# A change to a kernel

A Trainium2 kernel in raw Bass. Each change is traced through the code before it is run; then its result is given, and at the end why.

## The inputs

From the reference program:

~~~python
kernel_name = 'mk_seq_postln_d1_jaxref_r4_92e410'
~~~

The reference program's inputs, by name, type and shape:

~~~text
L0_attn_inputs: float32 [4, 2048, 256]
L0_attn_Wq: float32 [256, 256]
L0_attn_bq: float32 [256]
L0_attn_Wk: float32 [256, 256]
L0_attn_bk: float32 [256]
L0_attn_Wv: float32 [256, 256]
L0_attn_bv: float32 [256]
L0_attn_Wo: float32 [256, 256]
L0_attn_bo: float32 [256]
L0_ffn_w_gate: float32 [704, 256]
L0_ffn_w_up: float32 [704, 256]
L0_ffn_w_down: float32 [256, 704]
~~~

## The kernel

This version passes the check below. Parts that the changes do not touch are left out, as marked.

~~~python
import numpy as np
import concourse.bass as bass
from concourse import mybir
from contextlib import ExitStack
B, S, E = 4, 2048, 256
H, D = 16, 16
F = 704
TOK = B * S
P = 128
HG = 4
NG = H // HG
UNITS = B * NG
QC = 512
STEPS = UNITS * (S // QC)
KT = S // P
PARTS = 3
BIAS_ROWS = 2 * PARTS
# ... lines 18 to 21 left out
CHUNK = 512
CHUNKS = TOK // CHUNK
TILES = TOK // P
EPS = 1e-5
FP4_TIE = 1.0 - 2.0 ** -23
EXP_BITS = 0x7F800000
# ... lines 28 to 33 left out
def ring_order():
    order = []
    for g in range(KT):
        if g == CTX_GROUP:
            order.append(("ctx", 0))
        if g == MAXT_GROUP:
            order.append(("maxt", 0))
        order += [("score", HG * g + h) for h in range(HG)]
    return order
RING = ring_order()
# ... lines 44 to 78 stand in the diff
    with ExitStack() as ctx:
        sb = lambda n, s, d=f32: ctx.enter_context(nc.sbuf_tensor(n, s, d))
        sem = lambda n: ctx.enter_context(nc.semaphore(n))
        w = {n: sb(f"w{n}", [P, 2, E]) for n in "qkv"}
        bias = {n: sb(f"bias_{n}", [P, 2]) for n in "qk"}
        biasq4 = sb("biasq4", [P, 2])
        bv = sb("bv_all", [P, E])
        xT = [sb(f"xT{j}", [P, 2, CHUNK]) for j in range(2)]
        full = {n: sb(f"full_{n}", [P, 2, CHUNK]) for n in "qk"}
        rest = {n: sb(f"rest_{n}", [P, 2, CHUNK]) for n in "qk"}
# ... lines 89 to 95 stand in the diff
        wloaded, ffnw_loaded = sem("wloaded"), sem("ffnw_loaded")
        x_loaded = [sem(f"x_loaded{j}") for j in range(2)]
        proj = {n: sem(f"proj_{n}_done") for n in "qkv"}
        full_done = {n: sem(f"full_{n}_done") for n in "qk"}
        hi = {n: sem(f"hi_{n}_done") for n in "qk"}
        resid = {n: sem(f"resid_{n}_done") for n in "qk"}
        mid = {n: sem(f"mid_{n}_done") for n in "qk"}
        lo = {n: sem(f"lo_{n}_done") for n in "qk"}
        stored = {n: [sem(f"stored_{n}{j}") for j in range(2)] for n in "qk"}
        v_done = sem("v_done")
        bias_done = sem("bias_done")
        q_sems = [sem(f"wquant{i}") for i in range(8)]
# ... lines 108 to 126 stand in the diff
                for n in "qkv":
                    sp.dma_start(w[n][:], io[f"w{n}"].rearrange("(k p) n -> p k n", p=P)).then_inc(wloaded, 16)
                for n in "qk":
                    sp.dma_start(bias[n][:], io[f"b{n}"].rearrange("(m p) -> p m", p=P),
                                 allow_slow_non_contiguous=True).then_inc(wloaded, 16)
                xv = io["xT"].rearrange("(k p) t -> p k t", p=P)
                for j in range(2):
# ... lines 134 to 140 stand in the diff
                sp.dma_start(keep["ident"][:], io["ident"]).then_inc(ffnw_loaded, 16)
                sp.dma_start(keep["ident16"][:], io["ident16"]).then_inc(ffnw_loaded, 16)
                def chunk(v, j, last):
                    if not last:
                        sp.wait_ge(proj["v"], 2 * v + j + 1)
                        sp.dma_start(xT[j][:], xv[:, :, bass.ds((2 * v + j + 2) * CHUNK, CHUNK)]).then_inc(x_loaded[j], 16)
                    for n in "qk":
                        sp.wait_ge(lo[n], 2 * v + j + 1)
                        for m in range(2):
                            for g in range(2):
                                u = (v // 2) * NG + 2 * m + g
                                col = ((v % 2) * 2 + j) * CHUNK
                                sp.dma_start(
                                    dst[n][bass.ds(u, 1), :, :, bass.ds(col, CHUNK)].rearrange("u p r t -> r (u p) t"),
                                    parts[n][j][64 * g:64 * g + 64, :, m, :]).then_inc(stored[n][j], 16)
                with sp.Fori(0, CHUNKS // 2 - 1) as v:
                    for j in range(2):
                        chunk(v, j, False)
                for j in range(2):
                    chunk(CHUNKS // 2 - 1, j, True)
                for n in "qk":
                    for j in range(2):
                        sp.wait_ge(stored[n][j], STORES * (CHUNKS // 2))
            @block.tensor
            def _(pe):
                pe.wait_ge(wloaded, 6 * 16)
                def chunk(v, j, first):
                    c = 2 * v + j
                    pe.wait_ge(x_loaded[j], 16 * v + 16)
                    for n in "qk":
                        if not (first and j == 0):
                            pe.wait_ge(full_done[n], 2 * c)
                        for m in range(2):
                            for k in range(2):
                                mm = nc.tensor.matmul(bank[n][:, m * CHUNK:(m + 1) * CHUNK],
                                                      w[n][:, k, m * P:(m + 1) * P], xT[j][:, k, :],
                                                      start=k == 0, stop=k == 1)
                        mm.then_inc(proj[n], 1)
                    if not (first and j == 0):
                        pe.wait_ge(v_done, c)
                    for t in range(CHUNK // P):
                        for k in range(2):
                            mm = nc.tensor.matmul(bank["v"][:, t * E:(t + 1) * E], xT[j][:, k, t * P:(t + 1) * P],
                                                  w["v"][:, k, :], start=k == 0, stop=k == 1)
                    mm.then_inc(proj["v"], 1)
                for j in range(2):
                    chunk(0, j, True)
# ... lines 188 to 195 stand in the diff
                        mm = nc.tensor.transpose(tbank[0:cols, n % 2, i * rows:(i + 1) * rows], a, keep["ident"][0:rows, 0:rows])
                    mm.then_inc(wt_done, 1)
            @block.scalar
            def _(act):
                act.wait_ge(wloaded, 6 * 16)
                nc.scalar.mul(biasq4[:], bias["q"][:], 0.25).then_inc(bias_done, 1)
                act.wait_ge(bias_done, 1)
                use = {"q": (biasq4, 0.25), "k": (bias["k"], 1.0)}
                def chunk(v, j, first):
                    c = 2 * v + j
                    for n in "qk":
                        act.wait_ge(proj[n], c + 1)
                        if not (first and j == 0):
                            act.wait_ge(resid[n], c)
                            act.wait_ge(hi[n], c)
                        for m in range(2):
                            nc.scalar.activation(full[n][:, m, :], bank[n][:, m * CHUNK:(m + 1) * CHUNK], ACT.Identity,
                                                 bias=use[n][0][:, m:m + 1], scale=use[n][1]).then_inc(full_done[n], 1)
                        act.wait_ge(full_done[n], 2 * c + 2)
                        if not first:
                            act.wait_ge(stored[n][j], STORES * v)
                        nc.scalar.copy(parts[n][j][:, 0], full[n][:]).then_inc(hi[n], 1)
                    for n in "qk":
                        act.wait_ge(resid[n], c + 1)
                        nc.scalar.copy(parts[n][j][:, 1], rest[n][:]).then_inc(mid[n], 1)
                for j in range(2):
                    chunk(0, j, True)
# ... lines 223 to 229 stand in the diff
                        a = a.rearrange("p (c n) -> p c n", n=rows)
                    nc.scalar.copy(out, a).then_inc(wt_evac, 1)
            @block.vector
            def _(dve):
                dve.wait_ge(wloaded, 6 * 16)
                def chunk(v, j, first):
                    c = 2 * v + j
                    for n in "qk":
                        dve.wait_ge(hi[n], c + 1)
                        if not (first and j == 0):
                            dve.wait_ge(lo[n], c)
                        nc.vector.tensor_tensor(rest[n][:], full[n][:], parts[n][j][:, 0], ALU.subtract).then_inc(resid[n], 1)
                    dve.wait_ge(proj["v"], c + 1)
                    nc.vector.tensor_tensor(keep["v"][:, bass.ds(c * 4, 4), :],
                                            bank["v"][:].rearrange("p (t e) -> p t e", e=E),
                                            bv[:].unsqueeze(1).to_broadcast([P, 4, E]), ALU.add).then_inc(v_done, 1)
# ... lines 246 to 266 stand in the diff
    QT = QC // P
    with ExitStack() as ctx:
        sb = lambda n, s, d=f32: ctx.enter_context(nc.sbuf_tensor(n, s, d))
        ps = lambda n, s: ctx.enter_context(nc.psum_tensor(n, s, f32))
        sem = lambda n: ctx.enter_context(nc.semaphore(n))
# ... lines 272 to 301 left out
        def after(it, j):
            return (it, 1) if j == 0 else (it + 1, 0)
        LAST = STEPS // 2 - 1
        def registers(eng, name, n):
            return [eng.alloc_register(f"{name}{i}") for i in range(n)]
        def held(eng, reg, value, most):
            if isinstance(value, int):
                return value
            eng.reg_mov(reg, value)
            return eng.snap(reg, min_val=0, max_val=most)
        def over_steps(eng, body):
            for j in range(2):
                body(0, j, j == 0, False)
            with eng.Fori(1, LAST) as it:
# ... lines 316 to 319 left out
        with nc.Block() as block:
            @block.sync
            def _(sp):
                for par in range(2):
                    sp.dma_start(kst[6 * D:K_ALL, par * ROW:(par + 1) * ROW], io["krows"]).then_inc(loaded, 16)
                def load(u, par):
                    at = par * ROW
                    qsrc = scratch["q"][bass.ds(u, 1)].rearrange("u p (d h) t -> (u p d) (h t)", h=HG)
                    ksrc = scratch["k"][bass.ds(u, 1)].rearrange("u p (d h) t -> (u p d) (h t)", h=HG)
                    row = 0
                    for n in (3, 2, 1):
                        sp.dma_start(qst[row:row + n * D, bass.ds(at, ROW)], qsrc[0:n * D, :]).then_inc(loaded, 16)
                        row += n * D
                    sp.dma_start(qst[row:row + BIAS_ROWS, bass.ds(at, ROW)],
                                 io["qrows"][bass.ds(u % NG, 1)].rearrange("g r t -> (g r) t")).then_inc(loaded, 16)
                    row = 0
                    for part, n in enumerate((3, 2, 1)):
                        for _ in range(n):
                            sp.dma_start(kst[row:row + D, bass.ds(at, ROW)],
                                         ksrc[part * D:(part + 1) * D, :]).then_inc(loaded, 16)
                            row += D
                def store_max(it, j):
                    sp.wait_ge(m_evac, 2 * it + j + 1)
                    dst = qst[K_MAX:K_ALL, :].rearrange("r (a h t) -> r a h t", a=2, h=HG)
                    dst = dst[:, bass.ds(unit(it) % 2, 1), :, bass.ds(((it % 2) * 2 + j) * QC, QC)]
                    sp.dma_start(dst.rearrange("r a h t -> r (a h) t"), mrows[:, :]).then_inc(m_rows, 16)
                cdst = scratch["ctx"].rearrange("(b c t p) (g e) -> b c g p t e", b=B, c=S // QC, p=P, g=NG)
                def store_ctx(it, j):
                    sp.wait_ge(ctx_norm, 2 * it + j + 1)
                    d = cdst[bass.ds(unit(it) // NG, 1), bass.ds((it % 2) * 2 + j, 1), bass.ds(unit(it) % NG, 1)]
                    sp.dma_start(d.rearrange("b c g p t e -> p (b c g t) e"), ctxn[:]).then_inc(ctx_stored, 16)
                load(0, 0)
                store_max(0, 0)
                def four_steps(u, first, last):
                    if not last:
                        if not first:
                            sp.wait_ge(score, 4 * TICKS * u)
                        load(u + 1, (u + 1) % 2)
                    for i in range(4):
                        it, j = 2 * u + i // 2, i % 2
                        if not (first and i == 0):
                            store_ctx(*((it, 0) if j else (it - 1, 1)))
                        if not (last and i == 3):
                            store_max(*after(it, j))
                four_steps(0, True, False)
                with sp.Fori(1, UNITS - 1) as u:
# ... lines 366 to 368 left out
                sp.wait_ge(ctx_stored, 16 * STEPS)
            @block.gpsimd
            def _(pool):
# ... lines 372 to 375 left out
                def copy(it, j):
                    nc.gpsimd.tensor_tensor(vb[j][:, :, :, D:D + 1], ones[:], ones[:], ALU.mult).then_inc(ones_ready, 1)
                    u = unit(it)
                    src = keep["v"][:, bass.ds((u // NG) * KT, KT), bass.ds((u % NG) * (HG * D), HG * D)]
                    nc.gpsimd.tensor_copy(vb[j][:, :, :, 0:D], src.rearrange("p t (h d) -> p t h d", h=HG)).then_inc(v_ready, 1)
# ... lines 381 to 387 left out
            def _(pe):
                def max_slot(b, kb, n):
                    qt, h, half = n // (2 * HG), n // 2 % HG, n % 2
                    kb = kb + (h * S + half * 1024)
                    for i in range(2):
                        mm = nc.tensor.matmul(mbank[n % 2][:, i * 512:(i + 1) * 512],
                                              qst[0:K_MAX, bass.ds(b + (h * S + qt * P), P)],
                                              kst[0:K_MAX, bass.ds(kb + i * 512, 512)], start=True, stop=True)
                    mm.then_inc(mscore, 1)
                def max_transposes(step, bank):
                    pe.wait_ge(m_lo, step + 1)
                    out = ring[bank][:].bitcast(bf16)
                    for t in range(QT):
                        mm = nc.tensor.transpose(out[0:2 * HG, t * P:(t + 1) * P],
                                                 mparts[:, t].rearrange("p a h -> p (a h)"), keep["ident16"][:])
                    mm.then_inc(m_tr, 1)
                def pv_group(exps, step, j, g):
# ... lines 405 to 408 left out
                    for h in range(HG):
                        mm = nc.tensor.matmul(pvbank[32 * h:32 * h + 32, :], vb[j][:, g, h, :],
                                              probs[:, (HG * g + h) % (2 * HG), :], start=g == 0, stop=g == KT - 1)
                    mm.then_inc(pv, 1)
# ... lines 413 to 436 left out
                def step_body(it, j, first, last):
# ... lines 438 to 454 left out
                    for g in range(KT):
                        if g == CTX_GROUP and not first:
# ... lines 457 to 459 left out
                            for t in range(QT):
                                mm = nc.tensor.transpose(ring[n % 3][:, t * P:(t + 1) * P],
                                                         ctxT[:, t * P:(t + 1) * P], keep["ident"][:])
                            mm.then_inc(ctx_tr, 1)
# ... lines 464 to 469 left out
                        for h in range(HG):
# ... lines 471 to 477 left out
                            if h % 2 == 0:
# ... lines 479 to 482 left out
                                elif slot >= SLOTS and not no_second:
                                    pe.wait_ge(mslot, slots_done + (SLOTS + slot - 1))
                                    max_slot(queries2, keys2, slot - SLOTS)
                        if g:
                            if g == 1 and not first:
                                pe.wait_ge(ctx_copied, step)
                            pv_group(exps, step, j, g - 1)
                        elif not first:
# ... lines 491 to 497 left out
                for t in range(QT):
                    mm = nc.tensor.transpose(ring[n % 3][:, t * P:(t + 1) * P], ctxT[:, t * P:(t + 1) * P], keep["ident"][:])
                mm.then_inc(ctx_tr, 1)
            @block.scalar
            def _(act):
                def evacuate_max(step):
                    act.wait_ge(m_tr, step + 1)
                    nc.scalar.copy(mrows[:], ring[RING_AT["maxt", 0] % 3][:].bitcast(bf16)[0:2 * HG, 0:QC]).then_inc(m_evac, 1)
                def copy_ctx(step):
                    act.wait_ge(pv, KT * (step + 1))
                    nc.scalar.copy(ctxT[:], pvbank[:]).then_inc(ctx_copied, 1)
                evacuate_max(0)
                regs = registers(act, "act_base", 3)
                def step_body(it, j, first, last):
                    step = held(act, regs[0], 2 * it + j, STEPS)
                    scores = held(act, regs[1], TICKS * (2 * it + j), TICKS * STEPS)
                    groups = held(act, regs[2], KT * (2 * it + j), KT * STEPS)
                    act.get_value_cache().nocache = True
                    for t in range(TICKS):
                        g = t // HG
                        if t % HG == 0 and not (first and g < 2):
                            act.wait_ge(pv, groups + (g - 1))
                        if t == HG and not first:
# ... lines 521 to 530 left out
            def _(dve):
                def reduce_slot(slots, n):
                    dve.wait_ge(mscore, slots + (n + 1))
                    nc.vector.tensor_reduce(smax[:, n:n + 1], mbank[n % 2][:], axis=AX.X, op=ALU.max).then_inc(mslot, 1)
                def finish_max(slots, step):
# ... lines 536 to 538 left out
                    nc.vector.tensor_reduce(negm[:].rearrange("p t h -> p (t h)"), smax[:].rearrange("p (n a) -> p n a", a=2),
                                            axis=AX.X, op=ALU.max, negate=True).then_inc(m_neg, 1)
# ... lines 541 to 543 left out
                    nc.vector.tensor_tensor(mparts[:, :, 1, :], negm[:], mparts[:, :, 0, :], ALU.subtract).then_inc(m_lo, 1)
                def norm_ctx(step, first_store):
# ... lines 546 to 549 left out
                    nc.vector.reciprocal(rden[:], a[:, :, :, D]).then_inc(ctx_rden, 1)
                    dve.wait_ge(ctx_rden, step + 1)
                    nc.vector.tensor_tensor(ctxn[:].rearrange("p t (h d) -> p t h d", h=HG), a[:, :, :, 0:D],
                                            rden[:].unsqueeze(3).to_broadcast([P, QT, HG, D]), ALU.mult).then_inc(ctx_norm, 1)
# ... lines 554 to 560 left out
                def step_body(it, j, first, last):
# ... lines 562 to 567 left out
                    for n in range(EARLY, SLOTS):
                        if n == at and not first:
# ... lines 570 to 578 left out
def ffn_block(nc, io, keep, scratch):
    ACT, ALU, AX = mybir.ActivationFunctionType, mybir.AluOpType, mybir.AxisListType
    f32 = fp32()
    NB1, NB2 = E // 16, F // 16
    HT = 6
    with ExitStack() as ctx:
        sb = lambda n, s, d=f32: ctx.enter_context(nc.sbuf_tensor(n, s, d))
        ps = lambda n, s: ctx.enter_context(nc.psum_tensor(n, s, f32))
        sem = lambda n: ctx.enter_context(nc.semaphore(n))
        wo = sb("wo", [P, 2, E])
        bo = sb("bo_all", [P, E])
        mhalf = sb("minus_half", [P, 1])
        eps = sb("eps", [P, 1])
# ... lines 592 to 598 stand in the diff
        mv = [sb(f"mean_var{i}", [P, 2]) for i in range(2)]
        ve = [sb(f"var_eps{i}", [P, 1]) for i in range(2)]
        rstd = [sb(f"rstd{i}", [P, 1]) for i in range(2)]
        q1, t1, am1, sc1, rs1 = sb("q1", [P, E]), sb("t1", [P, E]), sb("am1", [P, NB1]), sb("sc1", [P, NB1]), sb("rs1", [P, NB1])
        q2, t2, am2, sc2, rs2 = sb("q2", [P, F]), sb("t2", [P, F]), sb("am2", [P, NB2]), sb("sc2", [P, NB2]), sb("rs2", [P, NB2])
        xq, hq = sb("xq", [P, E]), sb("hq", [P, F])
# ... lines 605 to 611 stand in the diff
        s = {n: sem(f"f_{n}") for n in names}
        s_q1 = [sem(f"f_q1_{i}") for i in range(8)]
        s_q2 = [sem(f"f_q2_{i}") for i in range(8)]
        in_loaded = [sem(f"f_in{i}") for i in range(4)]
        out_stored = [sem(f"f_out{i}") for i in range(2)]
# ... lines 617 to 628 stand in the diff
            n = 4 * v2 + j2
            if isinstance(v, int) and not 0 <= n < TILES:
                return None
            return n, v2, j2
        def positive(n):
            return not isinstance(n, int) or n > 0
        with nc.Block() as block:
            @block.sync
            def _(sp):
                sp.dma_start(wo[:], io["wo"].rearrange("(k p) n -> p k n", p=P)).then_inc(const, 16)
                sp.dma_start(bo[:], io["bo"].partition_broadcast(P)).then_inc(const, 16)
                def load(t):
                    n, v2, j2 = t
                    for dst, src in ((cx, scratch["ctx"]), (xn, io["x"])):
                        sp.dma_start(dst[:, j2, :], src[bass.ds(n * P, P), :]).then_inc(in_loaded[j2], 16)
# ... lines 644 to 650 stand in the diff
                        load(ahead)
                    if done:
                        n, v2, j2 = done
                        sp.wait_ge(s["out_done"], n + 1)
                        sp.dma_start(io["out"][bass.ds(n * P, P), :], ot[:, j2 % 2, :]).then_inc(out_stored[j2 % 2], 16)
                over_tiles(sp, body)
                for i in range(2):
                    sp.wait_ge(out_stored[i], 16 * (TILES // 2))
            @block.gpsimd
# ... lines 660 to 667 stand in the diff
                    pool.wait_ge(s[f"ve{i + 1}"], n + 1)
                    nc.gpsimd.tensor_tensor(rstd[i][:], ve[i][:], mhalf[:], ALU.pow).then_inc(s[f"rstd{i + 1}"], 1)
                def scale(out, q, sc, nb):
                    return nc.gpsimd.tensor_tensor(out[:].rearrange("p (b w) -> p b w", w=16), q[:].rearrange("p (b w) -> p b w", w=16),
                                                   sc[:].unsqueeze(2).to_broadcast([P, nb, 16]), ALU.mult)
# ... lines 673 to 680 stand in the diff
                        if positive(n):
                            pool.wait_ge(s["y1"], n)
                        nc.gpsimd.tensor_tensor(xb[:], xn[:, j2, :], bo[:], ALU.add).then_inc(s["xb_done"], 1)
                    if t := tile(v, j, 0):
                        pool.wait_ge(s_q1[7], t[0] + 1)
# ... lines 686 to 692 stand in the diff
                        scale(hq, q2, sc2, NB2).then_inc(s["hq_done"], 1)
                over_tiles(pool, body)
            @block.tensor
            def _(pe):
# ... lines 697 to 737 stand in the diff
                        mm.then_inc(s["hb_tr"], 1)
                    if t := tile(v, j, 1):
                        n = t[0]
                        pe.wait_ge(s["cT_done"], n + 1)
                        if positive(n):
                            pe.wait_ge(s["y1"], n)
# ... lines 744 to 750 stand in the diff
                        if positive(n):
                            pe.wait_ge(s["z1"], n)
                        for k in range(HT):
                            w = min(P, F - k * P)
# ... lines 755 to 787 stand in the diff
                    if here:
                        n = here[0]
# ... lines 790 to 830 stand in the diff
    scratch = {
        "q": nc.dram_tensor("q_parts", (UNITS, PARTS, D * HG, S), bf16, kind="Internal").ap(),
        "k": nc.dram_tensor("k_parts", (UNITS, PARTS, D * HG, S), bf16, kind="Internal").ap(),
        "ctx": nc.dram_tensor("context", (TOK, E), f32, kind="Internal").ap(),
    }
    with ExitStack() as ctx:
        sb = lambda n, s, d=f32: ctx.enter_context(nc.sbuf_tensor(n, s, d))
        keep = {"ident": sb("ident", [P, P]), "ident16": sb("ident16", [P, P], bf16),
                "gu": sb("gate_up_T", [P, 2, 2, F]), "down": sb("down_T", [P, 6, E])}
        with ExitStack() as vctx:
            keep["v"] = vctx.enter_context(nc.sbuf_tensor("v_all", [P, TOK // P, E], f32))
            project_block(nc, io, keep, scratch)
            attend_block(nc, io, keep, scratch)
        ffn_block(nc, io, keep, scratch)
# ... lines 845 to 847 left out
def shape_constants():
    x = (2.0 ** 8) ** (1.0 / H)
    rest, pieces = np.array([1.0 / x ** (i + 1) for i in range(H)], np.float32), []
    for _ in range(PARTS):
        piece = (bfloat16_bits(rest).astype(np.uint32) << 16).view(np.float32)
        pieces.append(piece)
        rest = rest - piece
    rows = np.stack(pieces + pieces).reshape(BIAS_ROWS, NG, HG, 1)
    qrows = np.broadcast_to(rows, (BIAS_ROWS, NG, HG, S)).transpose(1, 0, 2, 3).reshape(NG, BIAS_ROWS, ROW)
# ... lines 857 to 861 left out
    return {"qrows": bfloat16_bits(qrows), "krows": bfloat16_bits(krows), "ident": eye, "ident16": bfloat16_bits(eye)}
def kernel(**inputs):
# ... lines 864 to 866 left out
    x = a["inputs"].reshape(TOK, E)
    order = np.arange(E).reshape(NG, HG, D).transpose(0, 2, 1).reshape(-1)
    arrays = {
        "x": x, "xT": np.ascontiguousarray(x.T),
        "wq": np.ascontiguousarray(a["Wq"][:, order]), "wk": np.ascontiguousarray(a["Wk"][:, order]), "wv": a["Wv"],
# ... lines 872 to 876 left out
    io = {n: nc.dram_tensor(f"in_{n}", v.shape, mybir.dt.from_np(v.dtype), kind="ExternalInput").ap()
# ... lines 878 to 880 left out
    io["out"] = nc.dram_tensor("out", (TOK, E), fp32(), kind="ExternalOutput").ap()
    build(nc, io)
    r = run_bass_kernel_spmd(nc, [{f"in_{n}": v for n, v in arrays.items()}], core_ids=[0])
    return r.results[0]["out"].reshape(B, S, E)
~~~

## The check

Each version is built for the chip and then run in the instruction-level simulator with its race detector on. The run must end, and the outputs must be finite and agree with the reference within bounds. A version can fail by a data race, a semaphore race, a deadlock, NaN or inf, wrong values, a read of memory that it has not written, or a refusal by the build. The simulator fills memory that was never written with NaN and refuses most reads of bytes that still belong to an earlier tile.

## Change 1, to the kernel above

~~~diff
--- before.py
+++ after.py
@@ -44,35 +44,37 @@
 RING_AT = {what: n for n, what in enumerate(RING)}
 def fp32():
     return mybir.dt.float32
-def quantise(nc, dve, x, q, scale, tmp, nb, done, first, before_scale=None, before_q=None):
+def quantise(nc, dve, jobs):
     ALU, AX = mybir.AluOpType, mybir.AxisListType
     i32 = mybir.dt.int32
-    amax, rs, t = tmp
-    s_amax, s_scale, s_rs, s_xn, s_a, s_c, s_t, s_q = done
-    n = first + 1
-    x3 = x.rearrange("p (b w) -> p b w", w=16)
-    q3 = q.rearrange("p (b w) -> p b w", w=16)
-    nc.vector.tensor_reduce(amax, x3, axis=AX.X, op=ALU.max, apply_absolute_value=True).then_inc(s_amax, 1)
-    dve.wait_ge(s_amax, n)
-    if before_scale:
-        before_scale()
-    nc.vector.tensor_scalar(scale, amax, 1.0 / 6.0, 1e-12, ALU.mult, ALU.max).then_inc(s_scale, 1)
-    dve.wait_ge(s_scale, n)
-    nc.vector.reciprocal(rs, scale).then_inc(s_rs, 1)
-    dve.wait_ge(s_rs, n)
-    if before_q:
-        before_q()
-    shape = list(x3.shape)
-    nc.vector.scalar_tensor_tensor(q3, x3, FP4_TIE, rs.unsqueeze(2).to_broadcast(shape),
-                                   ALU.mult, ALU.mult).then_inc(s_xn, 1)
-    dve.wait_ge(s_xn, n)
-    nc.vector.tensor_scalar(t.bitcast(i32), q.bitcast(i32), EXP_BITS, None, ALU.bitwise_and).then_inc(s_a, 1)
-    dve.wait_ge(s_a, n)
-    nc.vector.tensor_scalar(t, t, 1.0, 1.5 * 2.0 ** 22, ALU.max, ALU.mult).then_inc(s_c, 1)
-    dve.wait_ge(s_c, n)
-    nc.vector.tensor_tensor(q, q, t, ALU.add).then_inc(s_t, 1)
-    dve.wait_ge(s_t, n)
-    nc.vector.tensor_tensor(q, q, t, ALU.subtract).then_inc(s_q, 1)
+    blocks = lambda a: a.rearrange("p (b w) -> p b w", w=16)
+    for x, q, scale, (amax, rs, c), done, n, ready, used, normed in jobs:
+        if ready is not None:
+            dve.wait_ge(ready, n + 1)
+        nc.vector.tensor_reduce(amax, blocks(x), axis=AX.X, op=ALU.max, apply_absolute_value=True).then_inc(done[0], 1)
+    for x, q, scale, (amax, rs, c), done, n, ready, used, normed in jobs:
+        dve.wait_ge(done[0], n + 1)
+        if used is not None:
+            dve.wait_ge(used, n)
+        nc.vector.tensor_scalar(scale, amax, 1.0 / 6.0, 1e-12, ALU.mult, ALU.max).then_inc(done[1], 1)
+    for x, q, scale, (amax, rs, c), done, n, ready, used, normed in jobs:
+        dve.wait_ge(done[1], n + 1)
+        nc.vector.reciprocal(rs, scale).then_inc(done[2], 1)
+    for x, q, scale, (amax, rs, c), done, n, ready, used, normed in sorted(jobs, key=lambda job: job[8] is not None):
+        if normed is None:
+            dve.wait_ge(done[2], n + 1)
+            nc.vector.scalar_tensor_tensor(blocks(q), blocks(x), FP4_TIE, rs.unsqueeze(2).to_broadcast(list(blocks(x).shape)),
+                                           ALU.mult, ALU.mult).then_inc(done[3], 1)
+            dve.wait_ge(done[3], n + 1)
+        else:
+            dve.wait_ge(normed, n + 1)
+        nc.vector.tensor_scalar(c.bitcast(i32), q.bitcast(i32), EXP_BITS, None, ALU.bitwise_and).then_inc(done[4], 1)
+        dve.wait_ge(done[4], n + 1)
+        nc.vector.tensor_scalar(c, c, 1.0, 1.5 * 2.0 ** 22, ALU.max, ALU.mult).then_inc(done[5], 1)
+        dve.wait_ge(done[5], n + 1)
+        nc.vector.tensor_tensor(q, q, c, ALU.add).then_inc(done[6], 1)
+        dve.wait_ge(done[6], n + 1)
+        nc.vector.tensor_tensor(q, q, c, ALU.subtract).then_inc(done[7], 1)
 def project_block(nc, io, keep, scratch):
     ACT, ALU = mybir.ActivationFunctionType, mybir.AluOpType
     f32, bf16 = fp32(), mybir.dt.bfloat16
@@ -89,7 +91,7 @@
         parts = {n: [sb(f"parts_{n}{j}", [P, PARTS, 2, CHUNK], bf16) for j in range(2)] for n in "qk"}
         bank = {n: ctx.enter_context(nc.psum_tensor(f"proj_{n}", [P, 2 * CHUNK], f32)) for n in "qkv"}
         tbank = ctx.enter_context(nc.psum_tensor("wt_bank", [P, 2, 512], f32))
-        wg = [sb(f"w_rows{n}", [88, 8 * E]) for n in range(2)]
+        wgu = sb("gate_up_rows", [88, 2 * 8 * E])
         wd = sb("wd_rows", [P, 2 * F])
         amax, wsc, wrs = (sb(n, [P, 44]) for n in ("w_amax", "w_scale", "w_rs"))
         wt, wq = sb("w_tmp", [P, F]), sb("w_q", [P, F])
@@ -108,19 +110,18 @@
         w_done, wt_done, wt_evac = sem("w_done"), sem("wt_done"), sem("wt_evac")
         STORES = 16 * 4
         dst = {"q": scratch["q"], "k": scratch["k"]}
-        slices = [(wg[n][:, s * 512:(s + 1) * 512], 88, 32) for n in range(2) for s in range(4)] \
-            + [(wd[:, c * F:(c + 1) * F], P, 44) for c in range(2)]
+        SLICES = [(88, 2 * 8 * E // 16 // 8), (P, 2 * F // 16 // 8)]
         groups = []
         for n in range(2):
             for k in range(2):
                 for half in range(2):
-                    src = [wg[n][:, j * E + k * P:j * E + (k + 1) * P] for j in range(4 * half, 4 * half + 4)]
-                    groups.append((src, 88, P, keep["gu"][:, k, n, half * 352:half * 352 + 352], 4 * n + 2 * half + 2))
+                    src = [wgu[:, (8 * n + i) * E + k * P:(8 * n + i) * E + (k + 1) * P] for i in range(4 * half, 4 * half + 4)]
+                    groups.append((src, 88, P, keep["gu"][:, k, n, half * 352:half * 352 + 352]))
         for c in range(2):
             src = [wd[:, c * F + k * P:c * F + (k + 1) * P] for k in range(5)]
-            groups.append((src[0:4], P, P, keep["down"][:, 0:4, c * P:(c + 1) * P], 9 + c))
-            groups.append((src[4:5], P, P, keep["down"][:, 4:5, c * P:(c + 1) * P], 9 + c))
-            groups.append(([wd[:, c * F + 5 * P:(c + 1) * F]], P, 64, keep["down"][0:64, 5:6, c * P:(c + 1) * P], 9 + c))
+            groups.append((src[0:4], P, P, keep["down"][:, 0:4, c * P:(c + 1) * P]))
+            groups.append((src[4:5], P, P, keep["down"][:, 4:5, c * P:(c + 1) * P]))
+            groups.append(([wd[:, c * F + 5 * P:(c + 1) * F]], P, 64, keep["down"][0:64, 5:6, c * P:(c + 1) * P]))
         with nc.Block() as block:
             @block.sync
             def _(sp):
@@ -134,7 +135,7 @@
                     sp.dma_start(xT[j][:], xv[:, :, j * CHUNK:(j + 1) * CHUNK]).then_inc(x_loaded[j], 16)
                 sp.dma_start(bv[:], io["bv"].partition_broadcast(P)).then_inc(wloaded, 16)
                 for n, name in enumerate(("wgate", "wup")):
-                    sp.dma_start(wg[n][:].rearrange("p (j k) -> p j k", j=8),
+                    sp.dma_start(wgu[:, n * 8 * E:(n + 1) * 8 * E].rearrange("p (j k) -> p j k", j=8),
                                  io[name].rearrange("(j p) k -> p j k", p=88)).then_inc(ffnw_loaded, 16)
                 sp.dma_start(wd[:].rearrange("p (c k) -> p c k", c=2),
                              io["wdown"].rearrange("(c p) k -> p c k", p=P)).then_inc(ffnw_loaded, 16)
@@ -188,8 +189,8 @@
                 with pe.Fori(1, CHUNKS // 2) as v:
                     for j in range(2):
                         chunk(v, j, False)
-                for n, (src, rows, cols, _, after) in enumerate(groups):
-                    pe.wait_ge(w_done, after)
+                for n, (src, rows, cols, _) in enumerate(groups):
+                    pe.wait_ge(w_done, CHUNKS)
                     if n >= 2:
                         pe.wait_ge(wt_evac, n - 1)
                     for i, a in enumerate(src):
@@ -223,7 +224,7 @@
                 with act.Fori(1, CHUNKS // 2) as v:
                     for j in range(2):
                         chunk(v, j, False)
-                for n, (src, rows, cols, out, _) in enumerate(groups):
+                for n, (src, rows, cols, out) in enumerate(groups):
                     act.wait_ge(wt_done, n + 1)
                     a = tbank[0:cols, n % 2, 0:len(src) * rows]
                     if len(out.shape) == 3:
@@ -246,21 +247,22 @@
                     for n in "qk":
                         dve.wait_ge(mid[n], c + 1)
                         nc.vector.tensor_tensor(parts[n][j][:, 2], rest[n][:], parts[n][j][:, 1], ALU.subtract).then_inc(lo[n], 1)
+                    rows, nb = SLICES[j]
+                    x = (wgu if j == 0 else wd)[:, bass.ds(v * (nb * 16), nb * 16)]
+                    q = wq[0:rows, 0:nb * 16]
+                    if first and j == 0:
+                        dve.wait_ge(ffnw_loaded, 5 * 16)
+                    quantise(nc, dve, [(x, q, wsc[0:rows, 0:nb], (amax[0:rows, 0:nb], wrs[0:rows, 0:nb], wt[0:rows, 0:nb * 16]),
+                                        q_sems, c, None, None if first and j == 0 else w_done, None)])
+                    dve.wait_ge(q_sems[7], c + 1)
+                    nc.vector.tensor_tensor(x.rearrange("p (b w) -> p b w", w=16), q.rearrange("p (b w) -> p b w", w=16),
+                                            wsc[0:rows, 0:nb].unsqueeze(2).to_broadcast([rows, nb, 16]),
+                                            ALU.mult).then_inc(w_done, 1)
                 for j in range(2):
                     chunk(0, j, True)
                 with dve.Fori(1, CHUNKS // 2) as v:
                     for j in range(2):
                         chunk(v, j, False)
-                dve.wait_ge(ffnw_loaded, 5 * 16)
-                for n, (x, rows, nb) in enumerate(slices):
-                    q = wq[0:rows, 0:nb * 16]
-                    quantise(nc, dve, x, q, wsc[0:rows, 0:nb],
-                             (amax[0:rows, 0:nb], wrs[0:rows, 0:nb], wt[0:rows, 0:nb * 16]), nb, q_sems, n,
-                             before_scale=(lambda: dve.wait_ge(w_done, n)) if n else None)
-                    dve.wait_ge(q_sems[7], n + 1)
-                    nc.vector.tensor_tensor(x.rearrange("p (b w) -> p b w", w=16), q.rearrange("p (b w) -> p b w", w=16),
-                                            wsc[0:rows, 0:nb].unsqueeze(2).to_broadcast([rows, nb, 16]),
-                                            ALU.mult).then_inc(w_done, 1)
 def attend_block(nc, io, keep, scratch):
     ACT, ALU, AX = mybir.ActivationFunctionType, mybir.AluOpType, mybir.AxisListType
     f32, bf16 = fp32(), mybir.dt.bfloat16
@@ -592,7 +594,9 @@
         cx = sb("ctx_in", [P, 4, E])
         xn = sb("x_in", [P, 4, E])
         cT, xqT, hqT = sb("cT", [P, 2 * P]), sb("xqT", [P, 2 * P]), sb("hqT", [P, HT * P])
-        xb, y, z = sb("xb", [P, E]), sb("y", [P, E]), sb("z", [P, E])
+        xb, y, z = sb("xb", [P, E]), sb("y", [P, E]), sb("z", [P, 2, E])
+        mone, tie = sb("minus_one", [P, 1]), sb("tie", [P, NB2])
+        nmean, nbias, rs2t = sb("nmean2", [P, 1]), sb("nbias2", [P, 1]), sb("rs2_tie", [P, NB2])
         x1 = sb("x1", [P, 4, E])
         ot = sb("out_tile", [P, 2, E])
         st = [sb(f"stats{i}", [P, 6]) for i in range(2)]
@@ -605,7 +609,7 @@
         sg, h = sb("silu_gate", [P, 2, F // 2]), sb("h", [P, F])
         G = ps("gu_bank", [P, 4, 512])
         HB, TB, OB, DB = ps("h_bank", [P, 512]), ps("t_bank", [P, 512]), ps("o_bank", [P, 512]), ps("d_bank", [P, 512])
-        names = """c_tr x_tr gu wo_mm ha_tr hb_tr down
+        names = """c_tr x_tr gu wo_mm rs2_tie xn2 nmean2 nbias2 ha_tr hb_tr down
                    cT_done xqT_done silu ha_done hb_done
                    xb_done ve1 ve2 rstd1 rstd2 xq_done hq_done
                    y1 st1 ag1 z1 st2 ag2 x1_done out_done h_done""".split()
@@ -617,12 +621,12 @@
         const = sem("f_const")
         mset = sem("f_mset")
         def over_tiles(eng, body):
-            for i in range(-1, 4):
+            for i in range(-2, 8):
                 body(i // 4, i % 4)
-            with eng.Fori(1, TILES // 4 - 1) as v:
+            with eng.Fori(2, TILES // 4 - 1) as v:
                 for j in range(4):
                     body(v, j)
-            for i in range(TILES - 4, TILES + 3):
+            for i in range(TILES - 4, TILES + 4):
                 body(i // 4, i % 4)
         def tile(v, j, off):
             v2, j2 = v + (j + off) // 4, (j + off) % 4
@@ -644,7 +648,7 @@
                 for n in range(4):
                     load((n, 0, n))
                 def body(v, j):
-                    here, ahead, done = tile(v, j, 0), tile(v, j, 4), tile(v, j, -3)
+                    here, ahead, done = tile(v, j, 0), tile(v, j, 4), tile(v, j, -4)
                     if here and ahead:
                         sp.wait_ge(s["c_tr"], here[0] + 1)
                         sp.wait_ge(s["xb_done"], here[0] + 1)
@@ -660,8 +664,10 @@
             def _(pool):
                 nc.gpsimd.memset(mhalf[:], -0.5).then_inc(mset, 1)
                 nc.gpsimd.memset(eps[:], EPS).then_inc(mset, 1)
+                nc.gpsimd.memset(mone[:], -1.0).then_inc(mset, 1)
+                nc.gpsimd.memset(tie[:], FP4_TIE).then_inc(mset, 1)
                 pool.wait_ge(const, 32)
-                pool.wait_ge(mset, 2)
+                pool.wait_ge(mset, 4)
                 def rsqrt(i, n):
                     pool.wait_ge(s[f"ag{i + 1}"], n + 1)
                     nc.gpsimd.tensor_tensor(ve[i][:], mv[i][:, 1:2], eps[:], ALU.add).then_inc(s[f"ve{i + 1}"], 1)
@@ -673,8 +679,20 @@
                 def body(v, j):
                     if t := tile(v, j, 0):
                         rsqrt(0, t[0])
-                    if t := tile(v, j, -3):
-                        rsqrt(1, t[0])
+                    if t := tile(v, j, -4):
+                        n = t[0]
+                        rsqrt(1, n)
+                        if positive(n):
+                            pool.wait_ge(s["out_done"], n)
+                        nc.gpsimd.tensor_tensor(nmean[:], mv[1][:, 0:1], mone[:], ALU.mult).then_inc(s["nmean2"], 1)
+                        pool.wait_ge(s["nmean2"], n + 1)
+                        nc.gpsimd.tensor_tensor(nbias[:], nmean[:], rstd[1][:], ALU.mult).then_inc(s["nbias2"], 1)
+                    if t := tile(v, j, -2):
+                        n = t[0]
+                        pool.wait_ge(s_q2[2], n + 1)
+                        nc.gpsimd.tensor_tensor(rs2t[:], rs2[:], tie[:], ALU.mult).then_inc(s["rs2_tie"], 1)
+                        pool.wait_ge(s["rs2_tie"], n + 1)
+                        scale(q2, h, rs2t, NB2).then_inc(s["xn2"], 1)
                     if t := tile(v, j, 1):
                         n, v2, j2 = t
                         pool.wait_ge(in_loaded[j2], 32 * (v2 + 1))
@@ -686,7 +704,7 @@
                         if positive(t[0]):
                             pool.wait_ge(s["x_tr"], t[0])
                         scale(xq, q1, sc1, NB1).then_inc(s["xq_done"], 1)
-                    if t := tile(v, j, -1):
+                    if t := tile(v, j, -2):
                         pool.wait_ge(s_q2[7], t[0] + 1)
                         if positive(t[0]):
                             pool.wait_ge(s["hb_tr"], t[0])
@@ -697,41 +715,16 @@
                 pe.wait_ge(const, 32)
                 ident = keep["ident"]
                 def body(v, j):
-                    if t := tile(v, j, 1):
-                        n, v2, j2 = t
-                        pe.wait_ge(in_loaded[j2], 32 * (v2 + 1))
-                        if positive(n - 3):
-                            pe.wait_ge(s["ha_done"], n - 3)
-                        for k in range(2):
-                            mm = nc.tensor.transpose(HB[:, k * P:(k + 1) * P], cx[:, j2, k * P:(k + 1) * P], ident[:])
-                        mm.then_inc(s["c_tr"], 1)
-                    if t := tile(v, j, -1):
-                        n = t[0]
-                        pe.wait_ge(s["xq_done"], n + 1)
-                        if positive(n - 1):
-                            pe.wait_ge(s["hb_done"], n - 1)
-                        for k in range(2):
-                            mm = nc.tensor.transpose(TB[:, k * P:(k + 1) * P], xq[:, k * P:(k + 1) * P], ident[:])
-                        mm.then_inc(s["x_tr"], 1)
-                        pe.wait_ge(s["xqT_done"], n + 1)
-                        if positive(n):
-                            pe.wait_ge(s["silu"], n)
-                            pe.wait_ge(s["h_done"], n)
-                        for half in range(4):
-                            for k in range(2):
-                                mm = nc.tensor.matmul(G[:, half, 0:F // 2], xqT[:, k * P:(k + 1) * P],
-                                                      keep["gu"][:, k, half // 2, (half % 2) * 352:(half % 2) * 352 + 352],
-                                                      start=k == 0, stop=k == 1)
-                        mm.then_inc(s["gu"], 1)
-                    if t := tile(v, j, -2):
+                    if t := tile(v, j, -3):
                         n = t[0]
                         pe.wait_ge(s["hq_done"], n + 1)
-                        ahead = tile(v, j, 1)
-                        if ahead:
+                        if ahead := tile(v, j, 1):
                             pe.wait_ge(s["cT_done"], ahead[0] + 1)
                         for k in range(3):
                             mm = nc.tensor.transpose(HB[:, k * P:(k + 1) * P], hq[:, k * P:(k + 1) * P], ident[:])
                         mm.then_inc(s["ha_tr"], 1)
+                        if ahead := tile(v, j, -2):
+                            pe.wait_ge(s["xqT_done"], ahead[0] + 1)
                         for k in range(3, HT):
                             w = min(P, F - k * P)
                             mm = nc.tensor.transpose(TB[0:w, (k - 3) * P:(k - 2) * P], hq[:, k * P:k * P + w], ident[:])
@@ -744,7 +737,27 @@
                         for k in range(2):
                             mm = nc.tensor.matmul(OB[:, 0:E], cT[:, k * P:(k + 1) * P], wo[:, k, :], start=k == 0, stop=k == 1)
                         mm.then_inc(s["wo_mm"], 1)
-                    if t := tile(v, j, -2):
+                    if t := tile(v, j, 2):
+                        n, v2, j2 = t
+                        pe.wait_ge(in_loaded[j2], 32 * (v2 + 1))
+                        if positive(n - 4):
+                            pe.wait_ge(s["ha_done"], n - 4)
+                        elif n > 0:
+                            pe.wait_ge(s["cT_done"], n)
+                        for k in range(2):
+                            mm = nc.tensor.transpose(HB[:, k * P:(k + 1) * P], cx[:, j2, k * P:(k + 1) * P], ident[:])
+                        mm.then_inc(s["c_tr"], 1)
+                    if t := tile(v, j, -1):
+                        n = t[0]
+                        pe.wait_ge(s["xq_done"], n + 1)
+                        if positive(n - 1):
+                            pe.wait_ge(s["hb_done"], n - 1)
+                        elif n > 0:
+                            pe.wait_ge(s["xqT_done"], n)
+                        for k in range(2):
+                            mm = nc.tensor.transpose(TB[:, k * P:(k + 1) * P], xq[:, k * P:(k + 1) * P], ident[:])
+                        mm.then_inc(s["x_tr"], 1)
+                    if t := tile(v, j, -3):
                         n = t[0]
                         pe.wait_ge(s["ha_done"], n + 1)
                         pe.wait_ge(s["hb_done"], n + 1)
@@ -755,33 +768,53 @@
                             mm = nc.tensor.matmul(DB[:, 0:E], hqT[0:w, k * P:(k + 1) * P], keep["down"][0:w, k, :],
                                                   start=k == 0, stop=k == HT - 1)
                         mm.then_inc(s["down"], 1)
+                    if t := tile(v, j, -1):
+                        n = t[0]
+                        pe.wait_ge(s["xqT_done"], n + 1)
+                        if positive(n):
+                            pe.wait_ge(s["silu"], n)
+                            pe.wait_ge(s["h_done"], n)
+                        for half in range(4):
+                            for k in range(2):
+                                mm = nc.tensor.matmul(G[:, half, 0:F // 2], xqT[:, k * P:(k + 1) * P],
+                                                      keep["gu"][:, k, half // 2, (half % 2) * 352:(half % 2) * 352 + 352],
+                                                      start=k == 0, stop=k == 1)
+                        mm.then_inc(s["gu"], 1)
                 over_tiles(pe, body)
             @block.scalar
             def _(act):
                 def body(v, j):
-                    if t := tile(v, j, 1):
+                    if t := tile(v, j, -3):
+                        act.wait_ge(s["ha_tr"], t[0] + 1)
+                        nc.scalar.copy(hqT[:, 0:3 * P], HB[:, 0:3 * P]).then_inc(s["ha_done"], 1)
+                        act.wait_ge(s["hb_tr"], t[0] + 1)
+                        nc.scalar.copy(hqT[:, 3 * P:5 * P], TB[:, 0:2 * P]).then_inc(s["hb_half"], 1)
+                        nc.scalar.copy(hqT[0:64, 5 * P:6 * P], TB[0:64, 2 * P:3 * P]).then_inc(s["hb_done"], 1)
+                    if t := tile(v, j, 2):
                         act.wait_ge(s["c_tr"], t[0] + 1)
                         nc.scalar.copy(cT[:], HB[:, 0:2 * P]).then_inc(s["cT_done"], 1)
                     if t := tile(v, j, -1):
                         act.wait_ge(s["x_tr"], t[0] + 1)
                         nc.scalar.copy(xqT[:], TB[:, 0:2 * P]).then_inc(s["xqT_done"], 1)
+                    if t := tile(v, j, -4):
+                        n, v2, j2 = t
+                        act.wait_ge(s["nbias2"], n + 1)
+                        if positive(2 * v2 + j2 // 2):
+                            act.wait_ge(out_stored[j2 % 2], 16 * (2 * v2 + j2 // 2))
+                        nc.scalar.activation(ot[:, j2 % 2, :], z[:, j2 % 2, :], ACT.Identity, bias=nbias[:],
+                                             scale=rstd[1][:]).then_inc(s["out_done"], 1)
+                    if t := tile(v, j, -1):
                         act.wait_ge(s["gu"], t[0] + 1)
                         nc.scalar.activation(sg[:], G[:, 0:2, 0:F // 2], ACT.Silu).then_inc(s["silu"], 1)
-                    if t := tile(v, j, -2):
-                        act.wait_ge(s["ha_tr"], t[0] + 1)
-                        nc.scalar.copy(hqT[:, 0:3 * P], HB[:, 0:3 * P]).then_inc(s["ha_done"], 1)
-                        act.wait_ge(s["hb_tr"], t[0] + 1)
-                        nc.scalar.copy(hqT[:, 3 * P:5 * P], TB[:, 0:2 * P]).then_inc(s["hb_half"], 1)
-                        nc.scalar.copy(hqT[0:64, 5 * P:6 * P], TB[0:64, 2 * P:3 * P]).then_inc(s["hb_done"], 1)
                 s["hb_half"] = sem("f_hb_half")
                 over_tiles(act, body)
             @block.vector
             def _(dve):
                 def body(v, j):
-                    here, gate, done = tile(v, j, 0), tile(v, j, -1), tile(v, j, -3)
+                    here, gate, done = tile(v, j, 0), tile(v, j, -2), tile(v, j, -4)
                     def stats(i, src, n):
                         dve.wait_ge(s["y1" if i == 0 else "z1"], n + 1)
-                        nc.vector.bn_stats(st[i][:], src[:]).then_inc(s[f"st{i + 1}"], 1)
+                        nc.vector.bn_stats(st[i][:], src).then_inc(s[f"st{i + 1}"], 1)
                         dve.wait_ge(s[f"st{i + 1}"], n + 1)
                     def aggregate(i):
                         nc.vector.bn_aggr(mv[i][:], st[i][:]).then_inc(s[f"ag{i + 1}"], 1)
@@ -790,41 +823,38 @@
                         dve.wait_ge(s["wo_mm"], n + 1)
                         dve.wait_ge(s["xb_done"], n + 1)
                         nc.vector.tensor_tensor(y[:], OB[:, 0:E], xb[:], ALU.add).then_inc(s["y1"], 1)
-                        stats(0, y, n)
+                        stats(0, y[:], n)
                     if done:
                         n, _, j2 = done
                         dve.wait_ge(s["down"], n + 1)
-                        if positive(n):
-                            dve.wait_ge(s["out_done"], n)
-                        nc.vector.tensor_tensor(z[:], DB[:, 0:E], x1[:, j2, :], ALU.add).then_inc(s["z1"], 1)
+                        if positive(n - 1):
+                            dve.wait_ge(s["out_done"], n - 1)
+                        nc.vector.tensor_tensor(z[:, j2 % 2, :], DB[:, 0:E], x1[:, j2, :], ALU.add).then_inc(s["z1"], 1)
                     if here:
                         aggregate(0)
                     if done:
-                        stats(1, z, n)
-                        if not here:
-                            aggregate(1)
+                        n, _, j2 = done
+                        if positive(n):
+                            dve.wait_ge(s["nmean2"], n)
+                        stats(1, z[:, j2 % 2, :], n)
+                    if gate:
+                        n = gate[0]
+                        dve.wait_ge(s["silu"], n + 1)
+                        nc.vector.tensor_tensor(h[:].rearrange("p (a n) -> p a n", a=2), sg[:], G[:, 2:4, 0:F // 2], ALU.mult).then_inc(s["h_done"], 1)
+                    if done:
+                        aggregate(1)
+                    jobs = []
                     if here:
                         n, _, j2 = here
                         dve.wait_ge(s["rstd1"], n + 1)
                         nc.vector.tensor_scalar(x1[:, j2, :], y[:], mv[0][:, 0:1], rstd[0][:], ALU.subtract, ALU.mult).then_inc(s["x1_done"], 1)
-                        if done:
-                            aggregate(1)
-                        dve.wait_ge(s["x1_done"], n + 1)
-                        free = (lambda: dve.wait_ge(s["xq_done"], n)) if positive(n) else None
-                        quantise(nc, dve, x1[:, j2, :], q1[:], sc1[:], (am1[:], rs1[:], t1[:]), NB1, s_q1, n, before_scale=free)
-                    if done:
-                        n, v2, j2 = done
-                        dve.wait_ge(s["rstd2"], n + 1)
-                        if positive(2 * v2 + j2 // 2):
-                            dve.wait_ge(out_stored[j2 % 2], 16 * (2 * v2 + j2 // 2))
-                        nc.vector.tensor_scalar(ot[:, j2 % 2, :], z[:], mv[1][:, 0:1], rstd[1][:], ALU.subtract, ALU.mult).then_inc(s["out_done"], 1)
+                        jobs.append((x1[:, j2, :], q1[:], sc1[:], (am1[:], rs1[:], t1[:]), s_q1, n,
+                                     s["x1_done"], s["xq_done"] if positive(n) else None, None))
                     if gate:
                         n = gate[0]
-                        dve.wait_ge(s["silu"], n + 1)
-                        nc.vector.tensor_tensor(h[:].rearrange("p (a n) -> p a n", a=2), sg[:], G[:, 2:4, 0:F // 2], ALU.mult).then_inc(s["h_done"], 1)
-                        dve.wait_ge(s["h_done"], n + 1)
-                        free = (lambda: dve.wait_ge(s["hq_done"], n)) if positive(n) else None
-                        quantise(nc, dve, h[:], q2[:], sc2[:], (am2[:], rs2[:], t2[:]), NB2, s_q2, n, before_scale=free)
+                        jobs.append((h[:], q2[:], sc2[:], (am2[:], rs2[:], t2[:]), s_q2, n,
+                                     s["h_done"], s["hq_done"] if positive(n) else None, s["xn2"]))
+                    quantise(nc, dve, jobs[::-1])
                 over_tiles(dve, body)
 def build(nc, io):
     f32, bf16 = fp32(), mybir.dt.bfloat16
~~~

### Trace

1. The hunks in order.
- `quantise` takes a list of jobs and staggers them; `normed` skips its multiply.
- Projection block: `wg` pair becomes `wgu` [88, 4096]; ten slices become 16, one per chunk; groups wait `w_done` for CHUNKS.
- FFN buffers: `z` gains two slots; `mone`, `tie`, `nmean`, `nbias`, `rs2t` are new, with semaphores rs2_tie, xn2, nmean2, nbias2.
- `over_tiles` bounds; sync's `done` offset -4.
- Pool: rsqrt 2 at -4, nmean/nbias, `scale(q2, h, rs2t)`, hq at -2.
- Tensor: reordered, with offsets 2, -1, -3.
- Scalar: reordered; writes `ot`.
- Vector: `gate` at -2, `done` at -4, jobs reversed.

2. Weight slices. SLICES[0] is (88, 4096/16/8 = 32), so 512 columns; v = 0..7 covers 4096. SLICES[1] is (128, 1408/16/8 = 11), so 176 columns; 8 × 176 = 1408. Both are multiples of 16, and F = 704 = 4 × 176, so no block crosses a row chunk. CHUNKS = 16, so `w_done` ends at 16. The wait on `ffnw_loaded` for 80 counts wgate, wup, wdown, ident, ident16: five DMAs. It runs once before the first use, and the vector queue is in order.

3. Reuse of `wsc`, `wq`, `wt` between slices. The reduce of slice c writes `amax` after slice c-1's scale read it; vector waited `done[1]` at c. `wsc` waits `w_done` ≥ c, so the previous product finished. `wrs` was read by a step whose `done[3]` was awaited; `wt` and `wq` follow later in the same chain. In the loop, n = c is an expression, and `used` is `w_done`. Pass closed. The added work sits after `lo`, on vector only; other engines wait on vector but vector waits on nothing later, so no cycle. Could sync hold back the weights? They are issued before the chunk loop.

4. `over_tiles`: TILES = 64. Prologue i = -2..7, `Fori(2, 15)` with j 0..3 gives 8..59, epilogue 60..67. `-2 // 4` is -1 with j = 2, giving n = 4·v2 + j2 correctly. In the loop, the smallest n is 8-4 = 4 and the largest 59+4 = 63, so offsets stay valid. `positive(n-4)` for offset 2 in the loop has n ≥ 10, fine. `positive(2*v2 + j2//2)` in the loop has v2 ≥ 1, fine. Tile 63 is done at i = 67. Good.

5. Iteration at i, steady state. Tensor order: HB/TB transposes of hq(i-3); Wo(i+1); c(i+2) into HB; xq(i-1) into TB; down(i-3); gu(i-1).
HB: hq(i-3) waits `cT_done` ≥ i+2, that is tile i+1, whose transpose was at i-1. c(i+2) waits `ha_done` ≥ n-4 = i-2, tile i-3. Good. For n = 1..4 the branch waits `cT_done` ≥ n. n = 4 is i = 2, where no hq ran (i-3 < 0). n = 5, i = 3: `ha_done` ≥ 1, and hq(0) waited cT 5. Good.
TB: hq(i-3) waits `xqT_done` ≥ i-1, tile i-2. xq(i-1) waits `hb_done` ≥ i-2, tile i-3. n = 1, i = 2: `positive(0)` false, so `xqT_done` ≥ 1. n = 2, i = 3: `hb_done` ≥ 1. Good.
At the end, i = 66: ahead tile(i-2) = 64 is None; hq(63) into TB, previous writer xq(63) at i = 64; its `xqT_done` 64 was awaited before gu(63). HB at i = 63: ahead 64 None; c(63) was read at i = 61 and `cT_done` 64 was awaited before Wo(63) at i = 62; hq(59), put into HB at i = 62, was read before down(59) in that body, which waits `ha_done` ≥ 60. Good. `hqT` overwrite: the printed scalar lines of tile n+1 write `hqT` after `ha_tr` n+2, in a body after down(n) was issued; tensor matmuls complete in program order, per the Trainium skill, so the transpose's increment implies down(n) has completed.

6. cT: scalar writes cT(i+2) after `c_tr`, issued after Wo(i+1). In-order completion covers the read. xqT(i-1): written after `x_tr`, issued after gu(i-2). Covered.
OB: Wo(i+1) waits `y1` ≥ i+1, tile i. DB: z at tile i-4 must precede down(i-3); the wait `z1` appears, in the fragment after `hb_done`, with n = i-3.
G: gu(i-1) waits `silu` and `h_done` ≥ i-1, tile i-2.

7. Does a cycle form? Vector at i: y(i) needs Wo(i) from i-1, xb(i) from pool i-1. z(i-4) needs down(i-4), from i-1. h(i-2) needs silu(i-2), i-1. x1(i) needs rstd1(i), pool at i, which needs ag1(i), before h. Vector's z(i-4) waits `out_done` ≥ i-5, tile i-6; scalar writes that at i-2. `stats(1)` waits `nmean2` ≥ i-4, tile i-5 at i-1, reading mv[1]. ag2 overwrites mv[1] after that wait, the stats wait coming before aggregate(1). Good.
Pool at i: rsqrt1(i), rsqrt2(i-4) needs ag2, which vector does without waiting on pool at i. `out_done` ≥ n, tile i-5, protects nbias. But rstd[1] is written by rsqrt(1, n) before that wait.

8. Is rstd[1] safe? Scalar's activation of tile n-1 reads `scale=rstd[1][:]` and increments `out_done` to n. Pool at tile n executes `rsqrt(1, n)`, whose wait is `pool.wait_ge(s["ag2"], n + 1)` and then `ve2`; only afterward comes `pool.wait_ge(s["out_done"], n)`. Does ag2(n) imply `out_done` n? Vector's z(n) waits `out_done` ≥ n-1 only, tile n-2. `stats` waits `nmean2` ≥ n, which pool issues before nbias(n-1), so before that activation. The intervening vector wait is `silu` of tile n+2 (gate = i-2, n = i-4). Scalar at i' = i-1 issues the activation of tile i'-4 = n-1, then Silu of tile i'-1 = i-2 = n+2. So Silu(n+2) is issued after the activation of n-1 on scalar, whose queue the Trainium skill calls strict FIFO, and vector waits `silu` ≥ n+3 before `aggregate(1)`. The h step precedes aggregate(1) in vector order; so ag2(n) follows Silu(n+2).

9. That holds while gate exists. At i = 66, n = 62: gate = 64, None. At i = 67, n = 63. At i = 66 vector's aggregate(62) has no silu wait in its body. Activation of tile 61 is scalar's at i = 65; the last Silu(63) is at i = 64. For n = 62, ag2(62) is ordered after z1(62), needing down(62) at i = 65, which waits `ha_done` and `hb_done` ≥ 63; scalar performs those at i = 65 before activation(61). The wait `nmean2` ≥ 62 comes before nbias(61). So neither chain covers activation(61) against the write of rstd[1] for tile 62. z(62) waits `out_done` ≥ 61, tile 60 only.

10. Can another chain cover it? Vector at i = 66 waits nothing on `rstd1`, as here is None. Pool at i = 65, after nbias(61), does hq(63): waits `s_q2[7]` 64 and `hb_tr` ≥ 63. `hb_tr` 63 is tile 62 at tensor i = 65, before activation(61) on scalar. At i = 66 pool waits `ag2` 63, `ve2`. The printed pool body holds no wait on scalar's activation there. Tensor's transposes of hq(63) at i = 66 produce `ha_tr`, not fed back into pool. So rstd[1] of tile 62 against the activation of tile 61 is unordered; tile 63 against tile 62 equally, since z(63) waits `out_done` 62, tile 61.

11. Other items. q2 ownership: xn2(i-2) overwrites q2 after `s_q2[2]` n+1; hq(n-1) read q2 on the same pool and `hq_done` is waited by vector's scale step `used`, before the reciprocal. h is read by pool, and h(n+1) is written after vector awaited `xn2`. rs2 likewise. `tie` is [P, 44], matching rs2. Job order: gate first, sorted puts x1 first; x1(i-4 slot) reuse: z(i-4) reads slot before x1(i), vector waits `z1`. Pool's mset counts four. Operands are SBUF on pool, legal.

12. Forecast: the added shapes, counts and order of waits hold in steady state, with values intended. The fault is in the epilogue, where the late `out_done` wait leaves the overwrite of rstd[1] unordered with the scalar read. A detector keyed on ordering would report it as a data race.

Verdict before the run: it fails with a data race (chance of passing: 24 in 100).

### Result

The version failed with a data race.

~~~text
RaceCondition: Single-core race (core 0)
WRITE(rstd1) without proper synchronization with prior op READ(rstd1) which is Activation instruction #4810, but this WRITE is only synchronized with Activation instructions through #4809.
Prior Instruction I-9953 : ACT Activation wait:S[f_out1]>=480 out=[dt.float32@out_tile_set+256:[[512, 128], [1, 256]]] in=[dt.float32@z_set+256:[[512, 128], [1, 256]], dt.float32@nbias2_set:[[1, 128], [1, 1]], dt.float32@rstd1_set:[[1, 128], [1, 1]], 0] func=ActivationFunctionType.Identity  update:S[f_out_done]++1
Current Instruction I-8986 :  PL TensorTensor wait:S[f_ve2]>=63 out=[dt.float32@rstd1_set:[[1, 128], [1, 1]]] in=[dt.float32@var_eps1_set:[[1, 128], [1, 1]], dt.float32@minus_half_set:[[1, 128], [1, 1]]] op=AluOpType.pow  update:S[f_rstd2]++1
~~~

## Trying a fix

Steps 8 to 10 found it. `f_ve2>=63` is Pool's `rsqrt(1, n)` at n = 62; `f_out1>=480` is 16 × 30, ScalarE's activation of tile 61, #4810. Pool's order reaches only #4809. The existing `out_done` wait must precede the `rstd[1]` write.

~~~diff
--- before.py
+++ after.py
@@ -682,7 +682,7 @@
                     if t := tile(v, j, -4):
                         n = t[0]
-                        rsqrt(1, n)
                         if positive(n):
                             pool.wait_ge(s["out_done"], n)
+                        rsqrt(1, n)
                         nc.gpsimd.tensor_tensor(nmean[:], mv[1][:, 0:1], mone[:], ALU.mult).then_inc(s["nmean2"], 1)
                         pool.wait_ge(s["nmean2"], n + 1)
~~~

With `out_done` at n awaited first, the activation of tile n-1 has finished before Pool overwrites `rstd[1]`, for tiles 62 and 63 too. That activation needs only `nbias2` of tile n-1, which Pool has already issued, so no cycle forms. No count or buffer changes. The remaining risk is a second race in the last bodies, or a value out of bounds from rounding `rs2` times `tie` first. Chance of passing: 87 in 100.

The patched version passed the check.

The run confirms that moving the wait closes the reported race and that the detector finds no other in the patched version, which was not run on a chip. The patch cures the fault. It adds an order only for tiles 62 and 63, since for earlier tiles `ag2` already came after the activation of tile n-1 (step 8); there the `ve2` add now waits for that activation too, which it did not need. The forecast's "needs only `nbias2`" is false: that activation also has `act.wait_ge(out_stored[j2 % 2], ...)`, a store that does not wait on the moved write.

## Why change 1 failed

The deciding rule, from the Trainium skill's architecture page, is that engines are ordered only by semaphores. Before the change VectorE's own wait gave that order: z(n) waited `out_done` at n, so the previous normalisation had ended before `ag2` let Pool go on. A chip is exposed too: if activation 61 is held past that write, for instance by `out_stored`, tile 61 would be scaled by tile 62's value (not run).

The trace in hindsight. Steps 8 to 10 decided it, and they hold. One detail of step 5 is false: the writer of TB before hq(63) at i = 66 is hq(62) at i = 65, not xq(63) at i = 64; the order still holds there, because down(62) in body 65 waits `hb_done` 63. The result bears out the answer of step 10: no other chain covers that pair. The second pair it named, tile 63 against tile 62, was not reported because the run stopped first; by the code it has the same fault, and in the patched version the moved wait covers it as well. No deciding line was left out.

To carry over. When a read moves to another engine in a software pipeline, check that the single buffer's next write is ordered after that read, by a wait on it or by a chain of waits, and run the check in the epilogue too, where a chain through a later tile's work disappears.
